# A change to a kernel

A Trainium2 kernel in raw Bass. Each change is traced through the code before it is run; then its result is given, and at the end why.

## The inputs

The reference program's inputs, by name, type and shape:

~~~text
L0_attn_x: float32 [2, 1024, 512]
L0_attn_log_decay: float32 [16]
L0_attn_Wq: float32 [512, 512]
L0_attn_Wk: float32 [512, 512]
L0_attn_Wv: float32 [512, 512]
L0_attn_Wo: float32 [512, 512]
L0_attn_Wg1: float32 [512, 32]
L0_attn_Wg2: float32 [32, 512]
L0_attn_norm_w: float32 [512]
L0_ffn_W1: float32 [2048, 512]
L0_ffn_W2: float32 [512, 2048]
L0_ffn_W3: float32 [2048, 512]
L1_attn_z: float32 [4, 512, 512]
L1_attn_W_bc: float32 [128, 512]
L1_attn_W_dt: float32 [512, 64]
L1_attn_b_dt: float32 [512]
L1_attn_A_log: float32 [512, 32]
L1_attn_D_param: float32 [512]
L1_ffn_w_gate_up: float32 [4096, 512]
L1_ffn_w_down: float32 [512, 2048]
~~~

## The kernel

This version passes the check below. Parts that the changes do not touch are left out, as marked.

~~~python
from contextlib import ExitStack
import concourse.bass as bass
from concourse import mybir
F32 = mybir.dt.float32
F32R = mybir.dt.float32r
BF16 = mybir.dt.bfloat16
I32 = mybir.dt.int32
ALU = mybir.AluOpType
ACT = mybir.ActivationFunctionType
P = 128
D = 512
KD = D // P
# ... lines 13 to 15 left out
NT = TOK // TT
# ... lines 17 to 76 left out
def attention_phase(nc, joint, w13a, en, cn, w13b, w13x, x_dram, aw_d, ld_tok, ld_feat, ld_cols, wg1_d, wg2_d, nw_d, w2n, w2h):
    with ExitStack() as ctx:
# ... lines 79 to 118 left out
        s_x = [p.sem(f"x_in{t}") for t in range(NT)]
# ... lines 120 to 149 left out
        ITEMS = sum(PER_ROUND, [])
# ... lines 151 to 153 left out
        def by_dve(items):
            return sum(n in ("kT", "wo", "mb") for n in items)
# ... lines 156 to 158 left out
        class Round:
            def __init__(self, t):
                self.t, self.prev, self.items = t, t - 1, PER_ROUND[t]
                self.first, self.tail, self.norms_x = t == 0, t == NT, self.items is NEXT
                self.base = sum(len(items) for items in PER_ROUND[:t])
# ... lines 164 to 182 left out
        with nc.Block() as block:
            @block.sync
            def _(sp):
                def load_x(t):
                    sp.dma_start(x[:, :, t * TT:(t + 1) * TT], x_dram[:, :, t * TT:(t + 1) * TT]).then_inc(s_x[t], 16)
# ... lines 188 to 433 left out
            def _(act):
# ... lines 435 to 452 left out
                def body(rd):
# ... lines 454 to 576 left out
                    else:
                        for i in range(1, NT):
                            act.wait_ge(s_x[i], 16)
# ... lines 580 to 704 left out
                        low_of_normed()
                    if rd.norms_x:
                        dve.wait_ge(s_ln, KD * (t - 1))
                    for c in range(CPT):
                        dve.wait_ge(s_pj, rd.done("kT", c))
                        dve.tensor_tensor(kd[:, c, :], rd.bank("kT", c), kdec[:, :], ALU.mult)\
                           .then_inc(s_dt, 1)
                    dve.wait_ge(*rd.out("gate", KD - 1))
                    dve.wait_ge(s_st, (CPT + 1) * t + 1)
                    for c in range(CPT):
                        n = CPT * t + c
                        for j in range(HPT):
                            dve.wait_ge(s_sc, HPT * n + j + 1)
                            dve.tensor_tensor(pr[:, j], scores[j], dmask[:, j], ALU.mult).then_inc(s_pr, 1)
                        dve.wait_ge(s_u, n + 1)
                        for m in range(KD):
                            mm = dve.scalar_tensor_tensor(out=st[:, m], in0=st[:, m], scalar=cdec[:, m:m + 1],
                                                          in1=u_ps[:, m], op0=ALU.mult, op1=ALU.add)
                        mm.then_inc(s_st, 1)
                        if not rd.first:
                            add_outputs(WO_BESIDE[c])
                        dve.wait_ge(s_o, n + 1)
                        gated = sig[:, :, c * CH:(c + 1) * CH]
                        dve.scalar_tensor_tensor(out=gated, in0=gated, scalar=1.0, in1=o_ps[:, :, :],
                                                 op0=ALU.add, op1=ALU.mult).then_inc(s_og, 1)
                        dve.wait_ge(s_st, n + t + 2)
                for rd in ROUNDS:
                    body(rd)
QD = P // NS
QB = 32 // QD
JB = P // 32
SPO = JB * QB
NO = NT * KD
STEPS = NO * SPO
AHEAD = 3
SMOOTH = 3
PIECES = 6 * HC
PER_PASS = UNITS * PIECES
CHUNKS = 2 * NT * NC
LAST_UNIT = 2 * NT * UNITS - 1
FIRST_TICK = -24
SCAN_TICK, SCAN_SPAN = 118, 536
LAST_TICK = 2 * NT * PER_PASS + 24
ALONE = (UNITS, LAST_UNIT + 1)
DOWN_PIECES = [(m, part) for m in range(KD) for part in range(HC // 2)]
PIECE_AT, GATE_END, UP_END, DOWN_END = {}, {}, {}, {}
def put(tick, kind, unit, which):
    PIECE_AT[tick] = kind, unit, which
    if kind == "down":
        if which[1] == HC // 2 - 1:
            DOWN_END[unit, which[0]] = tick
    elif which % 4 == 1:
        GATE_END[HC * unit + which // 4] = tick
    elif which % 4 == 3:
        UP_END[HC * unit + which // 4] = tick
for u_ in range(LAST_UNIT + 2):
    t_ = PIECES * u_
    if u_ in ALONE:
        down_at_ = list(range(2 * KD))
        order_ = sorted(DOWN_PIECES, key=lambda d: d[1])
    else:
        down_at_ = [4 * m + 2 + part for m, part in DOWN_PIECES]
        order_ = DOWN_PIECES
    if u_:
        for pos_, d_ in zip(down_at_, order_):
            put(t_ + pos_, "down", u_ - 1, d_)
    if u_ <= LAST_UNIT:
        for i_, pos_ in enumerate(pos for pos in range(PIECES) if pos not in down_at_):
            put(t_ + pos_, "gate_up", u_, i_)
ADD_TICK = {key: tick + (key[0] + 1 not in ALONE) for key, tick in DOWN_END.items()}
ADD_AT = {tick: key for key, tick in ADD_TICK.items()}
NORM_TILE = (2, 3, 0, 1, 0, 2, 3, 1, 0, 2, 1, 3, 2, 3)
NORM_SCRATCH = (1, 1, 0, 1, 1, 0, 1, 1, 0, 0, 1, 1, 0, 0)
PASSES_BEFORE_NORM = (0, 0, 1, 2, 2, 3, 4, 4, 5, 5, 6, 6, 7, 7)
NORM_WIDE = (2, 2, 2, 2, 1, 2, 2, 1, 1, 1, 1, 2, 2, 2)
NORM_BEFORE_FFN = (None, None, 0, 1, 4, 7, 9, 11)
NORM_AFTER_SCAN = NORM_BEFORE_FFN[NT:]
NORM_BEFORE_SCAN = (2, 3, 5, 6)
NORM_AT_END = (8, 10, 12, 13)
AT_ONCE = (NORM_BEFORE_SCAN[0], NORM_AT_END[-1])
# ... lines 785 to 795 stand in the diff
STATES_TICK = ((113, 114), (233, 235), (330, 332), (426, 428))
SOFT_TICK = ((108, (0,)), (114, (1, 2, 3)))
LOG_TICK = (None, 230, 331, 427)
PARTS_TICK = ((109, 123, 132, 141), (231, 240, 249, 258), (332, 342, 352, 362), (428, 436, 443, 450))
PARTS_STEPS = (0, 1, 2, 1, 3, 4, 5, 7)
PARTS_STEPS_FIRST = (0, 0, 0, 0, 0, 0, 0, 1)
PRE_TICK = (34, 58, 66, 74, 82) + tuple(126 + 22 * i for i in range(NC - 5))
def silu_stays(tick):
    return tick < SILU_UNTIL or tick >= SILU_FROM
def at_tick(ticks):
    return {tick: i for i, tick in enumerate(ticks)}
def at_tick_by_m(ticks, step=None):
    return {tick + (0 if step is None else (PARTS_STEPS if t or m else PARTS_STEPS_FIRST)[step]): (t, m)
            for t, row in enumerate(ticks) for m, tick in enumerate(row)}
def stretch(start, width):
    return [start + k // width for k in range(KD)]
MEAN_PARTS_AT = {tick: e for e, tick in MEAN_PARTS_TICK.items()}
MEAN_AT = {tick: e for e, tick in MEAN_TICK.items()}
VAR_PARTS_AT, VAR_AT = at_tick(VAR_PARTS_TICK), at_tick(VAR_TICK)
CENTRE_AT, SQUARE_AT, SCALE_AT, FIRST_SQUARE = {}, {}, {}, {}
for e_, w_ in enumerate(NORM_WIDE):
# ... lines 817 to 823 stand in the diff
    for k_, tick_ in enumerate(squares_):
        SQUARE_AT.setdefault(tick_, []).append((e_, k_))
    for k_, tick_ in enumerate([VAR_TICK[e_]] * KD if e_ in AT_ONCE else stretch(VAR_TICK[e_] + 1, w_)):
        SCALE_AT.setdefault(tick_, []).append((e_, k_))
SCALE_TICK_END = {e: VAR_TICK[e] if e in AT_ONCE else VAR_TICK[e] + 1 + (KD - 1) // w for e, w in enumerate(NORM_WIDE)}
SPLIT_AT = {b_ + k_: (p_, k_) for p_, b_ in enumerate(SPLIT_TICK) if p_ for k_ in range(KD)}
RANK_AT = at_tick(RANK_TICK)
RANK_COPY_AT = {tick + (t > 0): t for t, tick in enumerate(RANK_TICK)}
DT_AT = at_tick_by_m(DT_TICK)
STATES_AT = at_tick_by_m(STATES_TICK)
SIZE_AT, INPUT_AT, HIGH_AT, DELTA_STORE_AT, REST_AT, MID_AT, LOW_AT, PARTS_STORE_AT = (
    at_tick_by_m(PARTS_TICK, step) for step in range(8))
SOFT_AT = {tick: (0, ms) for tick, ms in SOFT_TICK}
EXP_AT = {tick if t_ or ms == (0,) else DT_TICK[0][KD - 1]: (t_, ms) for tick, (t_, ms) in SOFT_AT.items()}
EXP_AT.update({tick + 1: (t_, (m_,)) for tick, (t_, m_) in DT_AT.items() if t_})
LOG_AT = {LOG_TICK[t_] + min(m_, 2): (t_, (2, 3) if m_ == 2 else (m_,)) for t_ in range(1, NT) for m_ in range(KD - 1)}
NORM_IN_SCAN = [e for e, tick in enumerate(VAR_TICK) if SCAN_TICK <= tick < SCAN_TICK + SCAN_SPAN - 1]
PRE_AT = at_tick(PRE_TICK)
SILU_AT, HIDDEN_AT, H_SPLIT_AT = ({tick + n: idx for idx, tick in ends.items()}
                                  for ends, n in ((GATE_END, 1), (UP_END, 1), (UP_END, 2)))
W13_HIGH_AT = {UP_END[idx - 2] + 1: idx for idx in range(2, NC)}
RAW13_AT = {tick + 2: idx + 2 for tick, idx in W13_HIGH_AT.items() if idx + 2 < NC}
W2_HIGH_AT = {PIECES * u + tick: HC * u + c for u in range(UNITS) for c, tick in enumerate((1, 4, 9, 12) if u else (3, 9, 13, 18))}
RAW2_AT = {tick + 2: idx + 2 for tick, idx in W2_HIGH_AT.items() if idx + 2 < NC}
W13_STORE_AT = {tick + 3: idx for tick, idx in W13_HIGH_AT.items()}
W13_LOAD_AT = {}
W2_LOAD_AT = {}
for idx_ in range(NC, CHUNKS):
    for branch_, ends_ in enumerate((GATE_END, UP_END)):
        W13_LOAD_AT.setdefault(ends_[idx_ - 2] + 1, []).append((idx_, branch_))
for u_ in range(UNITS, LAST_UNIT + 1):
    for m_ in range(KD):
        W2_LOAD_AT.setdefault(DOWN_END[u_ - 1 - (u_ == UNITS), m_] + 1, []).append((u_, m_))
PARTS_BEFORE_NORM = [sum(low < FIRST_SQUARE[e] for low in LOW_AT) for e in range(len(NORM_TILE))]
def bank_of(name, key):
    if name == "down":
        return key[1] if key[0] + 1 in ALONE else 0
    return 3 if name in ("mean_parts", "mean", "var_parts", "var") and key == NORM_AFTER_SCAN[-1] else 0
TURN, TURNS = {}, [0, 0, 0, 0]
for tick_ in range(FIRST_TICK, LAST_TICK):
    for name_, at_ in (("mean_parts", MEAN_PARTS_AT), ("mean", MEAN_AT), ("var_parts", VAR_PARTS_AT), ("var", VAR_AT), ("rank", RANK_AT), ("states", STATES_AT), ("dt", DT_AT)):
        if tick_ in at_:
            b_ = bank_of(name_, at_[tick_])
            TURN[name_, at_[tick_]] = TURNS[b_]
            TURNS[b_] += 1
    if tick_ in ADD_AT:
        b_ = bank_of("down", ADD_AT[tick_])
        TURN["down", ADD_AT[tick_]] = TURNS[b_]
        TURNS[b_] += 1
SHARED_BANK_AT = (MEAN_PARTS_AT, MEAN_AT, VAR_PARTS_AT, VAR_AT, STATES_AT, DT_AT, RANK_AT, RANK_AT, RANK_AT)
OTHER_WORK = [sum(tick in at for at in SHARED_BANK_AT) for tick in range(SCAN_TICK + SCAN_SPAN + SMOOTH)]
STEP_SHARE = [1 + sum(OTHER_WORK[tick - SMOOTH:tick + SMOOTH + 1]) / (2 * SMOOTH + 1)
              for tick in range(SCAN_TICK, SCAN_TICK + SCAN_SPAN) for half in range(2)]
STEP_AT = {}
def place_steps():
    scale, reached, s = STEPS / sum(STEP_SHARE), 0.0, 0
    for i, share in enumerate(STEP_SHARE):
        if reached >= s and s < STEPS:
            STEP_AT[SCAN_TICK + i // 2, i % 2] = s
            s += 1
        reached += share * scale
    assert s == STEPS
place_steps()
NO_STEP = -10 ** 6
def step_at(tick, half):
    if SCAN_TICK <= tick < SCAN_TICK + SCAN_SPAN:
        return STEP_AT.get((tick, half), NO_STEP)
    if half:
        return NO_STEP
    return tick - SCAN_TICK if tick < SCAN_TICK else tick - SCAN_TICK - SCAN_SPAN + STEPS
def tile_of(o):
    return o // KD
def place(s):
    o, q = divmod(s, SPO)
    return o, q // JB, q % JB
def column(s):
    o, q = divmod(s, SPO)
    return (o % KD) * SPO + q
def carried(s):
    return tile_of(s // SPO) % TILES_PER_SEQ > 0
def keeps(s):
    return tile_of(s // SPO) % TILES_PER_SEQ < TILES_PER_SEQ - 1
def pairs_kept(s):
    return sum(keeps(2 * i) for i in range(s // 2 + 1))
def trunk_phase(nc, joint, w13a, w2a, w13x, w2b, sel_d, ysel_d, bsel_d, wall_d, wdt_d, fp_d, al_d, out):
# ... lines 909 to 913 left out
    with ExitStack() as ctx:
# ... lines 915 to 965 left out
        s_m, s_c, s_q, s_v, s_r, s_x, s_out = (p.sem(f"norm_{n}") for n in (
            "mean", "centred", "squares", "var", "rstd", "x", "out"))
        s_xh, s_xl = joint.xh, joint.xl
        s_mp, s_vp = p.sem("norm_mean_parts"), p.sem("norm_var_parts")
# ... lines 970 to 991 left out
        with nc.Block() as block:
            @block.sync
            def _(sp):
# ... lines 995 to 1072 left out
                def tile_out(e):
                    t = NORM_TILE[e]
                    for k in range(KD):
                        sp.wait_ge(s_x, KD * e + k + 1)
                        sp.dma_start(out[:, k, tok(t)], x[:, k, tok(t)]).then_inc(s_out, 16)
                constants()
                for tick in range(FIRST_TICK, LAST_TICK):
# ... lines 1080 to 1093 left out
                    for idx, branch in W13_LOAD_AT.get(tick, ()):
                        w13_load(idx, branch)
                    for unit, m in W2_LOAD_AT.get(tick, ()):
# ... lines 1097 to 1118 left out
            def _(pe):
# ... lines 1120 to 1164 left out
                def mean_parts(e):
# ... lines 1166 to 1174 left out
                    mm.then_inc(s_mp, 1)
# ... lines 1176 to 1188 left out
                def rank_of(t, half):
# ... lines 1190 to 1192 left out
                    for k in range(2 * half, 2 * half + 2):
                        pe.wait_ge(s_x, KD * NORM_BEFORE_SCAN[t] + k + 1)
# ... lines 1195 to 1218 left out
                        dt_of(*DT_AT[tick])
                def spread_inputs(pair):
                    s = 2 * pair
                    o, r, first = place(s)
                    if s % SPO == 0:
                        pe.wait_ge(s_ld[o % 2], 16 * 3 * JB * (o // 2 + 1))
                    if s >= NU:
                        pe.wait_ge(s_hs, s - NU + 2)
                    for j in (first, first + 1):
                        rows = slice(j * 32, j * 32 + 3 * 2 * QD)
                        mm = pe.matmul(uu[:, j], sel[rows, r % 2, :], stk[rows, o % 2, r // 2], tile_position=(j * 32, 0))
                    mm.then_inc(s_uu, 1)
                def sum_states(quad):
                    s = JB * quad
                    o, r, _ = place(s)
                    pe.wait_ge(s_hc, s + JB)
                    if r == 0 and o >= 1:
                        pe.wait_ge(s_yo, o)
                    for j in range(JB):
                        mm = pe.matmul(yb[j * 32:(j + 1) * 32, :], ysel[:, 32 - QD * (r + 1):64 - QD * (r + 1)], hc[(s + j) % NC_],
                                       start=(r == 0), stop=(r == QB - 1), skip_group_check=True,
                                       tile_position=(0, j * 32))
                    mm.then_inc(s_ys, 1)
                for tick in range(FIRST_TICK, LAST_TICK):
                    for half in range(2):
                        s = step_at(tick, half)
                        if s >= -1 and s % 2 == 1 and s + 1 < STEPS:
                            spread_inputs((s + 1) // 2)
                        if s >= LAG and (s - LAG) % JB == JB - 1 and s - LAG < STEPS:
                            sum_states((s - LAG) // JB)
                        bank_turn(tick, half)
                        ffn(tick, half)
            @block.scalar
            def _(act):
                def a_neg():
                    act.wait_ge(s_const, 112)
                    act.preload_act_table_set(LOG_EXP)
                    act.activation(a[:, :], a[:, :], ACT.Exp).then_inc(s_a, 1)
                    act.preload_act_table_set(SILU)
                    act.wait_ge(s_a, 1)
                    act.mul(a[:, :], a[:, :], -1.0).then_inc(s_a, 1)
                def w13_high(idx):
                    act.wait_ge(s_raw13[idx % 2], 16 * (idx // 2 + 1))
                    if idx >= W13:
                        act.wait_ge(s_u, idx - W13 + 1)
                        act.wait_ge(s_st13[idx % W13], 16 * (idx // W13))
                    act.copy(w13[idx % W13][:, :, 0], raw13[idx % 2]).then_inc(s_hi13, 1)
                def w2_high(idx):
                    act.wait_ge(s_raw2[idx % 2], 16 * (idx // 2 + 1))
                    raw, mean_of_row = raw2[idx % 2].rearrange("p (m t) -> p m t", m=KD), wmean[:, idx % 2:idx % 2 + 1]
                    unit, c = divmod(idx, HC)
                    if unit >= 2:
                        act.wait_ge(s_y, KD * (unit - 1))
                        act.wait_ge(s_st2[unit - 2], 16 * HC)
                    act.activation(w2_of(unit)[:, :, c, 0], raw, ACT.Copy, scale=-1.0 / D, accum_out=mean_of_row)\
                       .then_inc(s_wm, 1)
                    act.wait_ge(s_wm, idx + 1)
                    act.activation(raw, raw, ACT.Identity, bias=mean_of_row).then_inc(s_wc, 1)
                    act.wait_ge(s_wc, idx + 1)
                    act.copy(w2_of(unit)[:, :, c, 0], raw).then_inc(s_hi2, 1)
                def pre_centre(i):
                    act.wait_ge(s_bl, 16 * i + 16)
                    if i:
                        act.wait_ge(s_bs, 16 * i)
                    act.activation(pre_hl[:, :, 0], pre_raw, ACT.Copy, scale=-1.0 / D, accum_out=wmean[:, 2:3]).then_inc(s_bm, 1)
                    act.wait_ge(s_bm, i + 1)
                    act.activation(pre[:, 0], pre[:, 0], ACT.Identity, bias=wmean[:, 2:3]).then_inc(s_bc2, 1)
                def pre_high(i):
                    act.wait_ge(s_bc2, i + 1)
                    act.copy(pre_hl[:, :, 0].bitcast(F32R), pre_raw).then_inc(s_bh, 1)
                def silu(idx, alone):
                    if not alone:
                        act.preload_act_table_set(SILU)
                    act.wait_ge(s_g, idx + 1)
                    if idx >= RH:
                        act.wait_ge(s_y, KD * ((idx - RH) // HC + 1))
                    act.activation(sg[:, idx % RH], gate[:, :], ACT.Silu).then_inc(s_sg, 1)
                    if not alone:
                        act.preload_act_table_set(LOG_EXP)
                def h_high(idx):
# ... lines 1299 to 1307 stand in the diff
                    act.copy(mean[:, :], bank_for("mean", e)).then_inc(s_bank[bank_of("mean", e)], 1)
                def var_parts(e):
                    act.wait_ge(s_vp, e + 1)
                    if e:
                        act.wait_ge(s_x, KD * e)
                    act.mul(rstd[:, :], bank_for("var_parts", e), HD / D).then_inc(s_bank[bank_of("var_parts", e)], 1)
                def inverse_root(e, between_silus):
                    if between_silus:
                        act.preload_act_table_set(LOG_EXP)
                    act.wait_ge(s_v, e + 1)
                    act.activation(rstd[:, :], bank_for("var", e), ACT.Ln, bias=eps).then_inc(s_bank[bank_of("var", e)], 1)
                    act.wait_ge(*taken("var", e))
                    act.activation(rstd[:, :], rstd[:, :], ACT.Exp, scale=-0.5).then_inc(s_r, 1)
                    if between_silus:
                        act.preload_act_table_set(SILU)
                def square(e, k):
                    if e in ZERO_MEAN:
                        act.wait_ge(*taken("down", (PASS_BEFORE[e] * UNITS + UNITS - 1, k)))
                    else:
                        act.wait_ge(s_c, KD * WITH_MEAN.index(e) + k + 1)
                    if k == 0 and e:
                        act.wait_ge(s_v, e)
                        act.wait_ge(s_u, NC * PASSES_BEFORE_NORM[e])
                        act.wait_ge(s_p3, PARTS_BEFORE_NORM[e])
                    act.activation(squares_of(e)[:, k], x[:, k, tok(NORM_TILE[e])], ACT.Square).then_inc(s_q, 1)
                def x_high(f, k):
                    if f >= 2:
                        act.wait_ge(s_x, KD * NORM_BEFORE_FFN[f] + k + 1)
                    if f >= 2 and k == 0:
                        act.wait_ge(s_u, NC * (f - 1))
                        if f < 2 + NT:
                            act.wait_ge(s_p3, KD * (f - 1))
                            act.wait_ge(s_ds, 16 * KD * (f - 1))
# ... lines 1341 to 1346 stand in the diff
                    if t >= 2:
                        act.wait_ge(s_hc, KD * SPO * (t - 1))
                    act.copy((brep, crep)[i][:, t % 2], bank[:, :]).then_inc(s_bank[0], 1)
                def dt_take(t, m):
                    act.wait_ge(s_dt, KD * t + m + 1)
                    if m == 0:
                        act.wait_ge(s_u, NC * (t + 1))
                    act.activation(soft_of(t)[:, m], bank[:, :], ACT.Abs, bias=bdt[:, m:m + 1]).then_inc(s_ab, 1)
                    act.activation(delta_of(t)[:, m], bank[:, :], ACT.Relu, bias=bdt[:, m:m + 1]).then_inc(s_bank[0], 1)
                def soft_exp(t, ms):
                    n, part = KD * t + ms[-1] + 1, soft_of(t)[:, ms[0]:ms[-1] + 1]
                    act.wait_ge(s_ab, n)
                    act.activation(part, part, ACT.Exp, scale=-1.0).then_inc(s_ex, len(ms))
                def soft_log(t, ms):
                    n, part = KD * t + ms[-1] + 1, soft_of(t)[:, ms[0]:ms[-1] + 1]
                    act.wait_ge(s_ex, n)
                    act.activation(part, part, ACT.Ln, bias=1.0).then_inc(s_so, len(ms))
                def log_only(t, ms):
                    n, part = KD * t + ms[-1] + 1, soft_of(t)[:, ms[0]:ms[-1] + 1]
                    act.wait_ge(s_ex, n)
                    act.activation(part, part, ACT.Ln, bias=1.0).then_inc(s_so, len(ms))
                def part_high(t, m):
                    n = KD * t + m
                    act.wait_ge(s_du, n + 1)
                    if n:
                        act.wait_ge(s_wr, 16 * n)
                    act.copy(parts[:, 0], soft_of(t)[:, m]).then_inc(s_p0, 1)
                def part_mid(t, m):
                    act.wait_ge(s_p1, KD * t + m + 1)
                    act.copy(parts[:, 1], soft_of(t)[:, m]).then_inc(s_p2, 1)
                def decay(s):
                    pair = s // 2
                    if s % 2 == 0:
                        act.wait_ge(s_dr[pair % (NR // 2)], 16 * (pair // (NR // 2) + 1))
                    if s >= ND:
                        act.wait_ge(s_hs, s - ND + 1)
                    act.activation(da[:, s % ND], dring[:, s % NR], ACT.Exp,
                                   scale=a[:, column(s):column(s) + 1]).then_inc(s_da, 1)
                def carry(s):
                    act.wait_ge(s_hs, s + 2)
                    act.copy(last[:, column(s):column(s) + 2], hs[:, s % NH:s % NH + 2, TT - 1]).then_inc(s_ca, 1)
                act.preload_act_table_set(SILU)
                for tick in range(FIRST_TICK, LAST_TICK):
                    steps = step_at(tick, 0), step_at(tick, 1)
                    if tick > FIRST_TICK and silu_stays(tick) != silu_stays(tick - 1):
                        act.preload_act_table_set(SILU if silu_stays(tick) else LOG_EXP)
                    if tick in W13_HIGH_AT:
                        w13_high(W13_HIGH_AT[tick])
                    for s in steps:
                        if s == -1:
                            for first in range(AHEAD):
                                decay(first)
                        if 0 <= s and s + AHEAD < STEPS:
                            decay(s + AHEAD)
                        if s == -1:
                            states_copy(0, 1)
                    if tick in MEAN_PARTS_AT:
                        mean_parts(MEAN_PARTS_AT[tick])
                    if tick in MEAN_AT:
                        mean_copy(MEAN_AT[tick])
                    if tick in VAR_PARTS_AT:
                        var_parts(VAR_PARTS_AT[tick])
                    if tick in VAR_AT:
                        inverse_root(VAR_AT[tick], silu_stays(tick))
                    if tick in RANK_COPY_AT:
                        rank_copy(RANK_COPY_AT[tick])
                    if tick in STATES_AT and STATES_AT[tick] != (0, 1):
                        states_copy(*STATES_AT[tick])
                    if tick == PARTS_TICK[0][0]:
                        part_high(0, 0)
                    if tick in DT_AT:
                        dt_take(*DT_AT[tick])
                    if tick == PARTS_TICK[0][0]:
                        part_mid(0, 0)
                    if tick in SILU_AT and SILU_AT[tick]:
                        silu(SILU_AT[tick], silu_stays(tick))
                    if tick in H_SPLIT_AT:
                        h_high(H_SPLIT_AT[tick])
                    for s in steps:
                        if s >= 4 and s % 2 == 0 and s - 4 < STEPS and keeps(s - 4):
                            carry(s - 4)
                    for e, k in SQUARE_AT.get(tick, ()):
# ... lines 1429 to 1450 left out
            def _(dve):
# ... lines 1452 to 1460 left out
                def centre(e, k):
# ... lines 1462 to 1464 left out
                    dve.tensor_tensor(xt, xt, mean[:, :], ALU.subtract).then_inc(s_c, 1)
                def scale(e, k):
# ... lines 1467 to 1469 left out
                    dve.tensor_tensor(xt, xt, rstd[:, :], ALU.mult).then_inc(s_x, 1)
# ... lines 1471 to 1516 left out
                for tick in range(FIRST_TICK, LAST_TICK):
# ... lines 1518 to 1523 left out
                    for e, k in CENTRE_AT.get(tick, ()):
                        if e not in NORM_IN_SCAN:
                            centre(e, k)
                    for e, k in SCALE_AT.get(tick, ()):
# ... lines 1528 to 1537 left out
            def _(pool):
# ... lines 1539 to 1567 left out
                def centre(e, k):
# ... lines 1569 to 1571 left out
                    pool.tensor_tensor(xt, xt, mean[:, :], ALU.subtract).then_inc(s_c, 1)
                def scale(e, k):
# ... lines 1574 to 1576 left out
                    pool.tensor_tensor(xt, xt, rstd[:, :], ALU.mult).then_inc(s_x, 1)
# ... lines 1578 to 1594 left out
                for tick in range(FIRST_TICK, LAST_TICK):
# ... lines 1596 to 1602 left out
                    for e, k in CENTRE_AT.get(tick, ()):
                        if e in NORM_IN_SCAN:
                            centre(e, k)
                    for e, k in SCALE_AT.get(tick, ()):
# ... lines 1607 to 1707 left out
~~~

## The check

Each version is built for the chip and then run in the instruction-level simulator with its race detector on. The run must end, and the outputs must be finite and agree with the reference within bounds. A version can fail by a data race, a semaphore race, a deadlock, NaN or inf, wrong values, a read of memory that it has not written, or a refusal by the build. The simulator fills memory that was never written with NaN and refuses most reads of bytes that still belong to an earlier tile. The race detector takes semaphore waits and drains, with what follows from them, as order. Queue order serves between TensorE's matmuls and transposes, except in the row-tile case below; on another engine it does not order a compute instruction's write after an earlier compute instruction's read, whatever the distance. It also counts as data races, when nothing orders them, two engines on one PSUM bank and 32-partition quadrant, reads included; two matmuls from different row tiles of one tiling mode into one bank and quadrant; and two Pool instructions in which different Q7 cores both read or both write the same 16 partitions, the cores being counted from each operand's start partition. A wait on an engine's compute instruction covers its earlier compute instructions. Most reads of SBUF or PSUM bytes last written under another tensor's name are refused, padding included.

## Change 1, to the kernel above

~~~diff
--- before.py
+++ after.py
@@ -785,11 +785,12 @@
 ZERO_MEAN = NORM_BEFORE_SCAN + NORM_AT_END
 WITH_MEAN = [e for e in range(len(NORM_TILE)) if e not in ZERO_MEAN]
 PASS_BEFORE = {e: p for es, first in ((NORM_BEFORE_SCAN, 0), (NORM_AT_END, NT)) for p, e in enumerate(es, first)}
-MEAN_PARTS_TICK = {0: 8, 1: 41, 4: 269, 7: 449, 9: 537, 11: 660}
-MEAN_TICK = {0: 11, 1: 43, 4: 273, 7: 453, 9: 541, 11: 660}
+MEAN_PARTS_TICK = {0: 8, 1: 41, 4: 269, 7: 393, 9: 537, 11: 660}
+MEAN_TICK = {0: 11, 1: 43, 4: 273, 7: 396, 9: 541, 11: 660}
+SQUARES_TICK = {7: 456}
 VAR_PARTS_TICK = (16, 48, 105, 210, 281, 306, 402, 461, 498, 549, 594, 663, 690, 777)
 VAR_TICK = (19, 53, 105, 212, 283, 308, 404, 465, 500, 551, 596, 663, 692, 777)
-SPLIT_TICK = (FIRST_TICK, 84, 163, 282, 374, 469, 556, 665)
+SPLIT_TICK = (FIRST_TICK, 84, 163, 282, 374, 472, 562, 665)
 RANK_TICK = (106, 215, 312, 408)
 DT_TICK = ((107, 109, 111, 112), (216, 221, 225, 229), (317, 321, 325, 329), (413, 417, 421, 425))
 SILU_UNTIL, SILU_FROM = VAR_TICK[NORM_BEFORE_SCAN[0]], SCAN_TICK + SCAN_SPAN
@@ -817,7 +818,7 @@
     if e_ in ZERO_MEAN:
         squares_ = [ADD_TICK[PASS_BEFORE[e_] * UNITS + UNITS - 1, k] + 1 for k in range(KD)]
     else:
-        squares_ = stretch(MEAN_TICK[e_] + 3 - w_ + (w_ == 1), w_)
+        squares_ = stretch(SQUARES_TICK.get(e_, MEAN_TICK[e_] + 3 - w_ + (w_ == 1)), w_)
         for k_, tick_ in enumerate(stretch(MEAN_TICK[e_] + 1, w_)):
             CENTRE_AT.setdefault(tick_, []).append((e_, k_))
     FIRST_SQUARE[e_] = squares_[0]
@@ -1299,9 +1300,10 @@
                     act.wait_ge(s_h, idx + 1)
                     act.copy(hh[:, idx % RH], sg[:, idx % RH]).then_inc(s_hh, 1)
                 def mean_parts(e):
-                    act.wait_ge(s_mp, WITH_MEAN.index(e) + 1)
-                    if e:
-                        act.wait_ge(s_x, KD * e)
+                    n = WITH_MEAN.index(e)
+                    act.wait_ge(s_mp, n + 1)
+                    if n:
+                        act.wait_ge(s_c, KD * n)
                     act.mul(mean[:, :], bank_for("mean_parts", e), HD / D).then_inc(s_bank[bank_of("mean_parts", e)], 1)
                 def mean_copy(e):
                     act.wait_ge(s_m, WITH_MEAN.index(e) + 1)
@@ -1341,6 +1343,7 @@
                     act.copy(xh[:, f % 2, k], x[:, k, tok(f % NT)]).then_inc(s_xh, 1)
                 def rank_copy(t):
                     act.wait_ge(s_rm, t + 1)
+                    act.wait_ge(s_c, KD * sum(MEAN_TICK[e] < RANK_TICK[t] for e in WITH_MEAN))
                     act.copy(rbc[:, :], bank[:, :]).then_inc(s_bank[0], 1)
                 def states_copy(t, i):
                     act.wait_ge(s_bc, 2 * t + i + 1)
~~~

### Trace

1. The hunks in order.
   - Tick tables: norm 7's `MEAN_PARTS_TICK` goes 449 to 393 and its `MEAN_TICK` 453 to 396. `SQUARES_TICK = {7: 456}` is new. `SPLIT_TICK[5]` goes 469 to 472 and `[6]` 556 to 562. This touches PSUM bank 0's turns, `s_bank[0]`, `mean`, `x` tile 1 and `xh`.
   - Squares loop: the start of `squares_` comes from `SQUARES_TICK`.
   - `mean_parts` on ACT: its index into `s_mp` is unchanged, and the wait `s_x >= KD*e` becomes `s_c >= KD*n`.
   - `rank_copy`: an added wait on `s_c` before `rbc` is written.

2. Constants. `W2_HIGH_AT` enumerates four chunks per unit, and `which % 4` with 16 non-down places fits HC = 4, so PIECES = 24. The last norm's ticks (777) follow the final down pieces at 768..775 only when 8*UNITS*24 = 768, so UNITS = 4, PER_PASS = 96, ALONE = (4, 32) and NC = 16. `WITH_MEAN` = [0, 1, 4, 7, 9, 11].

3. Squares. NORM_WIDE[7] = 1, so the old start was 453+3-1+1 = 456, the same as the new entry. FIRST_SQUARE[7] stays 456, and `PARTS_BEFORE_NORM[7]` counts LOW ticks up to 450+5 = 455, giving 16 as before. Centres move to 397, 398, 399, 400. The square of each k still waits `s_c >= KD*3 + k + 1`. This closes.

4. `mean_parts` wait. `mean` is read by `centre`, each of which ends `.then_inc(s_c, 1)`. For e = 0, n = 0 and there is no earlier reader. For e = 1 the value is 4, for e = 4 it is 8, for e = 7 it is 12, for e = 11 it is 20. Does 12 cover the centres of norms 0, 1 and 4? Yes, four each. The old `s_x` wait had to go: at tick 393 it would ask for s_x >= 28, while norm 6's scales come at 405 and later. The new wait covers `mean`'s printed readers.

5. `rank_copy`. RANK_TICK = 106, 215, 312, 408. The means before each number 2, 2, 3 and 4, so the waits are 8, 8, 12 and 16. The centres for 16 are at 397..400 on Pool, before the copy at 409. By tick order these are attainable, provided norm 7's mean arrives.

6. Splits. f = 5 at 472..475 needs norm 7's scales (466..469), `s_u >= 64` (passes 0..3, over by 384) and `s_p3 >= 16` (455). Pass 5 starts at 480. f = 6 at 562..565 follows norm 9's scales at 552..555, and pass 6 starts at 576. Both are still in time.

7. Is tile 1's scan over by 393? In-range events number 49 in both versions, so the share sum is 1072+98 = 1170, half being 585. With 26 events before it, the half falls near tick 118+292.5-26 = 384.5. LAG and the output add are in omitted lines. The margin is about 8 ticks, and that question stays open.

8. Turns of bank 0. `bank_of("mean", 7)` is 0, since only norm 11 uses bank 3. `bank_of("down", (15, m))` is also 0, because 16 is not in ALONE. For unit index u = 16, t_ = 384 and the down pieces of unit 15 sit at `4 * m + 2 + part`: m=1 at 390, 391; m=2 at 394, 395; m=3 at 398, 399. `ADD_TICK` is DOWN_END + 1: 392, 396, 400.

9. mean_parts of 7 at 393 lies after the add of m=1 (392) and before the first piece of m=2 (394). It takes turn n+1 if down (15,1) has turn n. This place is free.

10. mean of 7 at 396 coincides with the add of (15,2). In the TURN loop the norm names are handled first and `if tick_ in ADD_AT` afterwards, so mean 7 gets turn n+2 and down (15,2) gets n+3. Yet PE issues the pieces of down (15,2) at ticks 394 and 395, in `ffn(tick, half)`, and mean 7 only at tick 396 in `bank_turn`. The order of turns and the order of issue on PE disagree.

11. Does a printed tick of the passing kernel do the same? Bank 0 events in units with ordinary down groups, mod 24: 41→17, 43→19, 48→0, 53→5, 210→18, 212→20, 215→23, 216→0, 221→5, 225→9, 229→13, 233→17, 235→19, 269→5, 273→9, 281→17, 283→19, 306→18, 308→20, 312→0, 402→18, 404→20, 449→17, 453→21, 461→5, 465→9, 537→9, 541→13, 549→21, 551→23. The others repeat 0, 5, 9, 13 or 17..20. None lies in 2..4, 6..8, 10..12 or 14..16, the spans from a group's first piece to its add. 660 is 12 mod 24 and 663 is 15, but norm 11 is in bank 3. Ticks 105..114 lie in the ALONE unit, whose down pieces end at 103. The new 396 is 12 mod 24, the first bank 0 event inside such a span.

12. What follows on the queues. `s_bank[b]` counts takings: each ACT taking increments it by one, and `taken("down", ...)` shows that down adds are counted too. A user with turn q may write the bank only when q earlier takings are done. PE's wait in the down path is in an omitted line, but a counter of this kind only lets down (15,2) begin at `s_bank[0]` >= n+3. That count includes ACT's `mean_copy(7)`, which waits `s_m >= 4`, incremented by PE's mean 7 matmul at tick 396. That matmul is behind the down pieces of ticks 394 and 395 in PE's in-order stream. PE then waits for itself.

13. Could another increment fill the count? Later turns are later PE work (down (15,3) at 398), and earlier turns total n+2 including mean_parts 7. No other taker remains, so the count stops one short of n+3. If the down path instead did not wait by its own turn, mean 7 would write bank 0 before the add of (15,2) took it, giving a race or wrong values. That alternative contradicts the purpose of TURN.

14. Weighing. The `s_c` waits, squares and splits close. The scan margin of step 7 is unresolved but would also end in a hang. The certain fault is mean 7 at tick 396 inside the down group 394..396 of bank 0: its turn precedes the group's turn while its issue follows it. The forecast is a deadlock with PE stopped at the down piece of tick 394, ACT at `mean_copy(7)`, and Pool at the centres of norm 7.

Verdict before the run: it deadlocks (chance of passing: 7 in 100).

### Result

The version deadlocked.

~~~text
DeadlockException: Deadlock detected!
simulate(): machine quiescent with 10 timeline(s) still parked — deadlock:
  Core 0: PE waits for ACT, ACT waits for PE.
  Core 0: PE is stuck at I-9171 (EventSemaphore, just before kernel.py:74): bank_taken0 (Sem186) is 99 and must be >= 100. ACT I-14594 (TensorCopy, kernel.py:1310) would add 1, but ACT is stuck at it; 86 more instructions would add to it.
  Core 0: ACT is stuck at I-14594 (TensorCopy, kernel.py:1310): norm_mean (Sem212) is 3 and must be >= 4. PE I-9196 (Matmult, kernel.py:1179) would add 1, but comes 21 instructions after I-9171, where PE is stuck; 2 more instructions would add to it.
  Core 0: PL is stuck at I-20944 (EventSemaphore, just before kernel.py:1596): scan_h (Sem243) is 266 and must be >= 267. DVE I-17934 (TensorScalarPtr, kernel.py:1501) would add 1, but comes 3 instructions after I-17929, where DVE is stuck; 245 more instructions would add to it.
  Core 0: DVE is stuck at I-17929 (TensorTensor, kernel.py:1487): scan_du_spread (Sem240) is 133 and must be >= 134. PE I-9177 (Matmult, kernel.py:1230) would add 1, but comes 5 instructions after I-9171, where PE is stuck; 122 more ins
~~~

## Trying a fix

Steps 10 to 12 found it: PE I-9171 needs `bank_taken0` 100 but reads 99; ACT I-14594, `mean_copy(7)`, would add one, but needs `norm_mean` 4 from PE I-9196, 21 instructions after I-9171. Norm 7's mean must fall between groups: tick 397 follows the add at 396.

~~~diff
--- before.py
+++ after.py
@@ -787,5 +787,5 @@
 PASS_BEFORE = {e: p for es, first in ((NORM_BEFORE_SCAN, 0), (NORM_AT_END, NT)) for p, e in enumerate(es, first)}
 MEAN_PARTS_TICK = {0: 8, 1: 41, 4: 269, 7: 393, 9: 537, 11: 660}
-MEAN_TICK = {0: 11, 1: 43, 4: 273, 7: 396, 9: 541, 11: 660}
+MEAN_TICK = {0: 11, 1: 43, 4: 273, 7: 397, 9: 541, 11: 660}
 SQUARES_TICK = {7: 456}
 VAR_PARTS_TICK = (16, 48, 105, 210, 281, 306, 402, 461, 498, 549, 594, 663, 690, 777)
~~~

Tick 397 is 13 modulo 24, the place norm 9's mean has at 541. Down (15, 2) now takes its turn first, and (15, 3) starts at 398. Centres move to 398..401, still before `rank_copy` at 409, and squares stay at 456. ACT had already passed norm 7's mean parts, so the tile 1 scan margin did not stop it. Left-out waits on `x` or a shared buffer could still hide a race; that risk is moderate. Chance of passing: 80 in 100.

The patched version passed the check.

The patched version passed, so moving norm 7's mean from 396 to 397 cures the cycle; it was not run on a chip. No wait was added or dropped, and the change keeps its early mean, one tick later. The feared race over left-out waits on `x` or a shared buffer did not show. The new `s_c` waits and the split ticks passed only together; no run tested either alone.

## Why change 1 failed

The rule is in the code: on a bank shared by numbered turns, one engine must issue its users in turn order. The turn loop goes by a group's add tick and numbers norm users first, while PE issues the group's pieces one and two ticks earlier. Before the change norm 7's mean was at 453, 21 modulo 24, clear of every group.

A chip would hang too (not run). The cycle lies in the program's own semaphores, and the Trainium skill's page on debugging hangs names unsatisfiable waits as a cause.

The trace in hindsight. Steps 8 to 12 decided it, with the real cause. The coincidence at tick 396, the norm-first numbering and residue 12 recount correctly, and the message's 99 against 100 fits n = 97.

Step 14 is false in "Pool at the centres of norm 7": Pool is stuck on `scan_h`, 266 against 267, behind DVE, which waits for PE's `scan_du_spread`.

Step 12 inferred PE's turn wait from left-out lines. The message confirms a wait of PE on the bank's count, so the race alternative in step 13 falls away. Step 7's doubt about the scan margin rested on left-out lines. The patched version keeps `MEAN_PARTS_TICK` 7 at 393 and ends, which settles that doubt.

To carry over. When a tick table entry moves for a user of a bank shared by numbered turns, compare the turn order with the engine's issue order. Test the new tick against every multi-tick group in that bank, from its first piece through its add tick, including how ties at one tick are numbered.
